# A change to a kernel

A Trainium2 kernel in raw Bass. Each change is traced through the code before it is run; then its result is given, and at the end why.

## The inputs

From the reference program:

~~~python
kernel_name = 'mk_seq_preln_d2_jaxref_r8_5cf0f2'
~~~

The reference program's inputs, by name, type and shape:

~~~text
L0_attn_x: float32 [1, 2048, 128]
L0_attn_w_qkv: float32 [384, 128]
L0_attn_w_out: float32 [128, 128]
L0_attn_gamma: float32 [128]
L0_attn_beta: float32 [128]
L0_ffn_W_r: float32 [128, 128]
L0_ffn_W_k: float32 [128, 128]
L0_ffn_W_v: float32 [128, 128]
L0_ffn_mu_r: float32 [128]
L0_ffn_mu_k: float32 [128]
L1_attn_Wq: float32 [128, 128]
L1_attn_Wk: float32 [128, 128]
L1_attn_Wv: float32 [128, 128]
L1_attn_Wp: float32 [128, 128]
L1_attn_bp: float32 [128]
L1_ffn_router_w: float32 [16, 128]
L1_ffn_correction_bias: float32 [16]
L1_ffn_gate_w: float32 [16, 128, 32]
L1_ffn_up_w: float32 [16, 128, 32]
L1_ffn_down_w: float32 [16, 32, 128]
L1_ffn_shared_gate_w: float32 [256, 128]
L1_ffn_shared_up_w: float32 [256, 128]
L1_ffn_shared_down_w: float32 [128, 256]
~~~

## The kernel

This version passes the check below. Parts that the changes do not touch are left out, as marked.

~~~python
from contextlib import ExitStack
import concourse.bass as bass
import numpy as np
from concourse import mybir
F32 = mybir.dt.float32
BF16 = mybir.dt.bfloat16
U32 = mybir.dt.uint32
ALU = mybir.AluOpType
ACT = mybir.ActivationFunctionType
AX = mybir.AxisListType
P = 128
T, C = 2048, 128
NT = T // P
H, HD = 16, 8
PAD = 16
CHUNK = 512
NC = T // CHUNK
TPC = CHUNK // P
EPS = 1e-5
HIGH, MID, LOW = range(3)
PAIRS = [(HIGH, HIGH), (HIGH, MID), (HIGH, LOW), (MID, HIGH), (MID, MID), (LOW, HIGH)]
RUNS = [[(0, 3, HIGH, 0), (3, 2, MID, 0), (5, 1, LOW, 0)], [(0, 3, HIGH, 1), (3, 2, HIGH, 1), (5, 1, HIGH, 0)]]
ROW_BIAS = HD * len(PAIRS)
ROW_MAX = ROW_BIAS + 3
ROW_PAD = ROW_MAX + 3
KR = 96
WK = PAD + T + PAD
HALF = 16
QB = P - 2 * HALF
NB = -(-T // QB)
G = 4
HG = H // G
VC = HD + 1
SECOND_HALF = (PAD + T // 2 - P) // QB + 1
ADD_LAG, STAT_LAG, NORM_LAG, TURN_LAG, KEEP_LAG = 3, 6, 7, 10, 9
FIRST_UNIT = list(range(0, 32, 2)) + list(range(1, 32, 2))
MASKED = -1e30
A_BANKS = (0, 1, 7)
LAST_BANKS = (4, 5, 0, 1)
E, TOPK, EG, TOPG, HE, HS = 16, 4, 4, 2, 32, 256
MT_R = E * HE // P
MT_S = HS // P
MT = MT_R + MT_S
EARLY = 14
MT_ORDER = list(range(MT_R, MT)) + list(range(MT_R))
class Count:
    def __init__(self, eng, sem, base=0):
        self.eng, self.sem, self.n = eng, sem, base
    def up(self, ins):
        ins.then_inc(self.sem, 1)
        self.n = self.n + 1
    def settle(self):
        self.eng.wait_ge(self.sem, self.n)
def build(nc, a, out):
    ctx = ExitStack()
    with ctx:
        def sb(name, shape, dt=F32):
            return ctx.enter_context(nc.sbuf_tensor(name, shape, dt))
        def sem(name):
            return ctx.enter_context(nc.semaphore(name))
        QA = sb("QA", [P, H, T], BF16)
        KA = sb("KA", [P, H, WK], BF16)
        X = sb("X", [P, NT, C])
        big = sb("big", [P, G * T])
        OT = big[:, :].rearrange("p (g n) -> p g n", g=G)
        q_parts = big[:, 0:3 * T // 2].bitcast(BF16).rearrange("p (i n) -> p i n", i=3)
        k_parts = big[:, 3 * T // 2:3 * (T + WK) // 2].bitcast(BF16).rearrange("p (i n) -> p i n", i=3)
        V = sb("V", [P, NB, H, VC])
        V1 = V[:, 0:NT, :, :]
        ring = sb("ring", [P, 8 * CHUNK + 64])
        PR = ring[:, 0:8 * CHUNK].rearrange("p (b n) -> p b n", b=8)
        XT = ring[:, 0:WK]
        xhat = ring[:, WK:WK + 2 * CHUNK].rearrange("p (b t c) -> p b t c", b=2, t=TPC)
        resid = ring[:, WK + 2 * CHUNK:WK + 4 * CHUNK].rearrange("p (b n) -> p b n", b=2)
        masked = ring[0:QB, 4 * CHUNK:8 * CHUNK].rearrange("p (b h n) -> p b h n", b=G, h=HG)
        vflat = V[:, :, :, :].rearrange("p a b c -> p (a b c)")
        mix = vflat[:, 0:6 * CHUNK].rearrange("p (b n) -> p b n", b=6)
        On = vflat[:, 0:2 * C].rearrange("p (b c) -> p b c", b=2)
        OnT = vflat[:, 2 * C:4 * C].rearrange("p (b c) -> p b c", b=2)
        wqkv = [sb("wqkv0", [P, 3 * C]), sb("wqkv1", [P, 3 * C])]
        wo = [sb("wo0", [P, C]), sb("wo1", [P, C])]
        wmix = sb("wmix", [P, 3, C])
        vecs = sb("vecs", [P, 6])
        GAMMA, BETA, MU_R, MU_K, OM_R, OM_K = (vecs[:, i:i + 1] for i in range(6))
        ident = sb("ident", [P, P])
        identb = sb("identb", [P, P], BF16)
        maskA = sb("maskA", [QB, P])
        maskB = sb("maskB", [P, HG, QB], BF16)
        bp = sb("bp", [P, C])
        half = sb("half", [P, TPC])
        stats = sb("stats", [P, TPC, 6])
        mv = sb("mv", [P, NT, 2])
        rs = sb("rs", [P, NT])
        rs1 = sb("rs1", [P, NT])
        tmp4 = sb("tmp4", [P, 3, NT])
        shift = rs1
        rawmax = sb("rawmax", [P, 2, 32])
        block_max = rawmax[0:QB, :, :].rearrange("p a b -> p (a b)")[:, 0:3 * H].rearrange("p (b h) -> p b h", b=3)
        rowmax = sb("rowmax", [P, 16])
        negres = sb("negres", [P, 16])
        mparts = sb("mparts", [P, P], BF16)
        zero16 = sb("zero16", [P, 16])
        minus_max = sb("minus_max", [P, 16])
        mrow = sb("mrow", [48, P], BF16)
        rz = sb("rz", [P, 2, H])
        qaf = QA[:, :, :].rearrange("p h n -> p (h n)").bitcast(F32)
        gate = qaf[:, 0:512]
        upw = qaf[:, 512:1024]
        down = qaf[:, 1024:1536].rearrange("p (m c) -> p m c", m=MT_R)
        sgate = qaf[:, 1536:1792]
        sup = qaf[:, 1792:2048]
        sdown = qaf[:, 2048:2304].rearrange("p (m c) -> p m c", m=MT_S)
        router = qaf[:, 2304:2320]
        cbias = qaf[:, 2320:2336]
        spread = qaf[:, 2336:2336 + 256].bitcast(BF16).rearrange("p (m n) -> p m n", m=MT_R)
        combT = qaf[:, 2600:2600 + T // 2].bitcast(BF16)
        silu = qaf[:, 3700:3700 + 2 * CHUNK].rearrange("p (b n) -> p b n", b=2)
        hid = qaf[:, 4800:4800 + 3 * MT * CHUNK].rearrange("p (b m n) -> p b m n", b=3, m=MT)
        kaf = KA[:, :, :].rearrange("p h n -> p (h n)").bitcast(F32)
        rt = kaf[:, 0:16 * NT * E].rearrange("p (b t e) -> p b t e", b=16, t=NT)
        pre = kaf[:, 10 * NT * E:16 * NT * E].rearrange("p (b t e) -> p b t e", b=3, t=NT)
        combp = kaf[:, 16 * NT * E:16 * NT * E + NT * 24].bitcast(BF16).rearrange("p (t i) -> p t i", t=NT)
        ps = ctx.enter_context(nc.psum_tensor("ps", [P, 8, CHUNK], F32))
        q_kept = nc.dram_tensor("q_kept", [3, HD, H, T], BF16).ap()
        k_kept = nc.dram_tensor("k_kept", [3, HD, H, WK], BF16).ap()
        x_d = a["x"].rearrange("(c t p) n -> c p t n", c=NC, p=P)
        out_d = out.rearrange("(c t p) n -> c p t n", c=NC, p=P)
        x_in = [sem(f"x_in{c}") for c in range(NC)]
        w_in = sem("w_in")
        w2_in = sem("w2_in")
        bp_added = sem("bp_added")
        ones_ready = sem("ones_ready")
        om_ready = sem("om_ready")
        x_ready = [None] + [sem(f"x_ready{n}") for n in (1, 2, 3)]
        stats_ready = [sem(f"stats_ready{n}") for n in range(4)]
        rstd_ready = [sem(f"rstd_ready{n}") for n in range(4)]
        xhat_ready = [sem(f"xhat_ready{n}") for n in range(4)]
        turned = [sem(f"turned{n}") for n in range(4)]
        xt_ready = [sem(f"xt_ready{n}") for n in range(4)]
        dve = sem("dve")
        pool = sem("pool")
        resid_in_x = sem("resid_in_x")
        L = range(2)
        qk_made = [sem(f"qk_made{n}") for n in L]
        high_ready = [sem(f"high_ready{n}") for n in L]
        resid_ready = [sem(f"resid_ready{n}") for n in L]
        mid_ready = [sem(f"mid_ready{n}") for n in L]
        low_ready = [sem(f"low_ready{n}") for n in L]
        v_made = [sem(f"v_made{n}") for n in L]
        v_ready = [sem(f"v_ready{n}") for n in L]
        parts_kept = [sem(f"parts_kept{n}") for n in L]
        rows_in = [sem(f"rows_in{n}") for n in L]
        first_in = sem("first_in")
        qk_in = [[sem(f"qk_in{n}_{g}") for g in range(G)] for n in L]
        zeroed = [sem(f"zeroed{n}") for n in L]
        a_made = [sem(f"a_made{n}") for n in L]
        a_read = [sem(f"a_read{n}") for n in L]
        mparts_ready = [sem(f"mparts_ready{n}") for n in L]
        mid_max = [sem(f"mid_max{n}") for n in L]
        rowmax_ready = sem("rowmax_ready")
        mt_made = [sem(f"mt_made{n}") for n in L]
        mrow_ready = [sem(f"mrow_ready{n}") for n in L]
        mrow_in = [sem(f"mrow_in{n}") for n in L]
        b_made = [sem(f"b_made{n}") for n in L]
        exp_done = [sem(f"exp_done{n}") for n in L]
        pv_done = [sem(f"pv_done{n}") for n in L]
        o_kept = [sem(f"o_kept{n}") for n in L]
        o_turned = [sem(f"o_turned{n}") for n in L]
        on_ready = [sem(f"on_ready{n}") for n in L]
        on_turned = [sem(f"on_turned{n}") for n in L]
        ont_ready = [sem(f"ont_ready{n}") for n in L]
        proj_made = [sem(f"proj_made{n}") for n in L]
        mixed = sem("mixed")
        rk_made = sem("rk_made")
        sig_ready = sem("sig_ready")
        relu_ready = sem("relu_ready")
        kact_ready = sem("kact_ready")
        vm_made = sem("vm_made")
        logits_made = sem("logits_made")
        scores_ready = sem("scores_ready")
        comb_ready = sem("comb_ready")
        comb_turned = sem("comb_turned")
        combT_ready = sem("combT_ready")
        g_made = sem("g_made")
        u_made = sem("u_made")
        silu_ready = sem("silu_ready")
        gu_ready = sem("gu_ready")
        cb_made = sem("cb_made")
        hid_ready = sem("hid_ready")
        down_made = sem("down_made")
        y_ready = sem("y_ready")
        stored = sem("stored")
        block = ctx.enter_context(nc.Block())
        def part(s, i, c):
            first = c * CHUNK + s * PAD
            return (q_parts, k_parts)[s][:, i, first:first + CHUNK]
        @block.sync
        def _(sp):
            def weight(dst, src, s=w_in):
                sp.dma_start(dst, src).then_inc(s, 16)
            sp.dma_start(X[:, 0:TPC, :], x_d[0]).then_inc(x_in[0], 16)
            weight(ident[:, :], a["ident"])
            weight(vecs[:, 0:4], a["vecs"])
            weight(wqkv[0][:, :], a["wqkv0"])
            for c in range(1, NC):
                sp.dma_start(X[:, c * TPC:(c + 1) * TPC, :], x_d[c]).then_inc(x_in[c], 16)
            weight(identb[:, :], a["identb"], w2_in)
            weight(maskA[:, :], a["maskA"], w2_in)
            weight(maskB[:, :, :], a["maskB"], w2_in)
            weight(wo[0][:, :], a["wo0"], w2_in)
            weight(wmix[:, :, :], a["wmix"], w2_in)
            weight(wqkv[1][:, :], a["wqkv1"], w2_in)
            weight(wo[1][:, :], a["wo1"], w2_in)
            weight(bp[:, :], a["bp_rows"], w2_in)
            def operands(n):
                if n == 1:
                    sp.wait_ge(b_made[0], NB * HG)
                    sp.wait_ge(mrow_in[0], 48 * NB)
                if n == 0:
                    sp.dma_start(QA[ROW_BIAS:ROW_BIAS + 3, :, :], a["ones"][:, :, 0:T]).then_inc(rows_in[n], 16)
                    sp.dma_start(QA[ROW_MAX:KR, :, :], a["zeros"][:, :, 0:T]).then_inc(rows_in[n], 16)
                    sp.dma_start(KA[ROW_PAD:KR, :, :], a["zeros"][0:KR - ROW_PAD]).then_inc(rows_in[n], 16)
                    sp.dma_start(KA[ROW_MAX:ROW_MAX + 3, :, :], a["ones"]).then_inc(rows_in[n], 16)
                else:
                    sp.dma_start(QA[ROW_MAX:ROW_MAX + 3, :, :], a["zeros"][0:3, :, 0:T]).then_inc(rows_in[n], 16)
                sp.dma_start(KA[ROW_BIAS:ROW_BIAS + 3, :, :], a[f"kbias{n}"]).then_inc(rows_in[n], 16)
                for c in range(NC):
                    for s in range(2):
                        sp.wait_ge(high_ready[n], 2 * c + s + 1)
                        sp.wait_ge(low_ready[n], 2 * c + s + 1)
                        first = c * CHUNK + (PAD if s and (c or n) else 0)
                        end = (c + 1) * CHUNK + (PAD if s else 0) + (PAD if s and c == NC - 1 and n == 0 else 0)
                        if n == 0 and c == 0 and s == 1:
                            sp.wait_ge(zeroed[0], 1)
                        kept, source = ((q_kept, q_parts), (k_kept, k_parts))[s]
                        sp.dma_start(kept[:, :, :, first:end].rearrange("i d h n -> (d h) i n"), source[:, :, first:end])\
                          .then_inc(parts_kept[n], 16)
                    if c == NC // 2 - 1:
                        sp.wait_ge(parts_kept[n], 16 * NC)
                        for i in range(len(PAIRS)):
                            load_pair(i, 0, slice(0, H if n == 0 else HG), qk_in[0][0] if n == 0 else first_in)
                if n == 0:
                    return
                sp.wait_ge(parts_kept[n], 2 * NC * 16)
# ... lines 245 to 259 left out
            def load_pair(i, half_, heads, loaded):
                q_cols = slice(half_ * T // 2, (half_ + 1) * T // 2)
                k_cols = (slice(0, PAD + T // 2), slice(PAD + T // 2, WK))[half_]
                rows = slice(HD * i, HD * (i + 1))
                sp.dma_start(QA[rows, heads, q_cols], q_kept[PAIRS[i][0], :, heads, q_cols]).then_inc(loaded, 16)
                sp.dma_start(KA[rows, heads, k_cols], k_kept[PAIRS[i][1], :, heads, k_cols]).then_inc(loaded, 16)
# ... lines 266 to 292 left out
        def _(pe):
            def turn_xhat(n, c, banks):
                pe.wait_ge(xhat_ready[n], c + 1)
                if c >= 2:
                    pe.wait_ge(xt_ready[n], c - 1)
                for i in range(TPC):
                    mm = pe.transpose(ps[:, banks[c % 2], i * P:(i + 1) * P], xhat[:, c % 2, i, :], ident[:, :])
                mm.then_inc(turned[n], 1)
            def qk(n, c):
                pe.wait_ge(xt_ready[2 * n], c + 1)
                for s in range(2):
                    if c >= 1:
                        pe.wait_ge(resid_ready[n], 2 * (c - 1) + s + 1)
                        pe.wait_ge(high_ready[n], 2 * (c - 1) + s + 1)
                    pe.matmul(ps[:, 2 + s, :], wqkv[n][:, s * C:(s + 1) * C],
                              XT[:, PAD + c * CHUNK:PAD + (c + 1) * CHUNK], start=True, stop=True).then_inc(qk_made[n], 1)
            def values(n, blocks):
                for b in blocks:
                    k = b // 4
                    if b % 4 == 0 and k >= 2:
                        pe.wait_ge(v_ready[n], k - 1)
                    first = b * QB if n == 0 else PAD + b * P
                    nk = min(P, WK - first)
                    mm = pe.matmul(ps[0:nk, 4 + k % 2, (b % 4) * P:(b % 4 + 1) * P], XT[:, first:first + nk],
                                   wqkv[n][:, 2 * C:3 * C], start=True, stop=True)
                    if b % 4 == 3 or b == (NB if n == 0 else NT) - 1:
                        mm.then_inc(v_made[n], 1)
# ... lines 320 to 381 left out
            def sums(t, g):
                nq, k = min(QB, T - t * QB), HG * t + g
                nk = min(P, WK - t * QB)
                pe.wait_ge(exp_done[0], k + 1)
                if g == 0 and t >= 2:
                    pe.wait_ge(o_kept[0], t - 1)
                for hh in range(HG):
                    mm = pe.matmul(ps[32 * hh:32 * hh + VC, 4 + t % 2, g * QB:g * QB + nq], V[0:nk, t, g * HG + hh, :],
                                   PR[0:nk, g, hh * QB:hh * QB + nq], start=True, stop=True, skip_group_check=True)
                mm.then_inc(pv_done[0], 1)
            LEAD = 4
            for i in range(NB + LEAD + 1):
                for g in range(G):
                    if i < NB:
                        a_scores(i, g)
                    if g == 3 and 1 <= i <= NB:
                        pe.wait_ge(mparts_ready[0], i)
                        if i >= 2:
                            pe.wait_ge(mrow_ready[0], i - 1)
                        pe.transpose(ps[:, 6, :].bitcast(BF16)[0:48, 0:QB], mparts[0:QB, 0:48],
                                     identb[0:QB, 0:QB]).then_inc(mt_made[0], 1)
                    if LEAD <= i < NB + LEAD:
                        b_scores(i - LEAD, g)
                    k = HG * (i - LEAD) + g - 1
                    if 0 <= k < HG * NB:
                        sums(k // HG, k % HG)
            pe.wait_ge(o_kept[0], NB)
            def receptance_keys(c):
                pe.wait_ge(mixed, 2 * c + 1)
                if c == 0:
                    pe.wait_ge(x_ready[1], NT)
                else:
                    pe.wait_ge(sig_ready, c)
                for i in range(TPC):
                    mm = pe.matmul(ps[:, 0, i * P:(i + 1) * P], mix[:, 0, i * P:(i + 1) * P], wmix[:, 0, :],
                                   start=True, stop=True)
                mm.then_inc(rk_made, 1)
                pe.wait_ge(mixed, 2 * c + 2)
                if c >= 1:
                    pe.wait_ge(relu_ready, c)
                pe.matmul(ps[:, 1, :], wmix[:, 1, :], mix[:, 1, :], start=True, stop=True).then_inc(rk_made, 1)
            for j in range(NT + TURN_LAG - TPC):
                project(0, j)
                if j >= TURN_LAG and (j - TURN_LAG) % TPC == 0:
                    turn_xhat(1, (j - TURN_LAG) // TPC, (6, 7))
            receptance_keys(0)
            turn_xhat(1, NC - 1, (6, 7))
            for c in range(NC + 2):
                if c < NC:
                    pe.wait_ge(kact_ready, c + 1)
                    if c >= 1:
                        pe.wait_ge(x_ready[2], c)
                    for i in range(TPC):
                        mm = pe.matmul(ps[:, 4, i * P:(i + 1) * P], mix[:, 3, i * P:(i + 1) * P], wmix[:, 2, :],
                                       start=True, stop=True)
                    mm.then_inc(vm_made, 1)
                if c + 1 < NC:
                    receptance_keys(c + 1)
                if 1 <= c <= NC:
                    turn_xhat(2, c - 1, (6, 7))
                if c >= 2:
                    qk(1, c - 2)
            pe.wait_ge(x_ready[2], NC)
            pe.wait_ge(low_ready[1], 2 * NC)
            def a_tile(u, g, k, hh, qt, half_, q0):
                n = u * 32 + k
                if not isinstance(n, int) or n >= 2:
                    pe.wait_ge(a_read[1], n - 1)
                h = g * HG + hh
                for i in range(2):
                    k0 = PAD + half_ * 1024 + i * CHUNK
                    mm = pe.matmul(ps[:, 2 * (k % 2) + i, :], QA[0:KR, h, bass.ds(q0 + qt * P, P)],
                                   KA[0:KR, h, k0:k0 + CHUNK], start=True, stop=True)
                mm.then_inc(a_made[1], 1)
            def b_tile(u, g, kt, hh, q0, last):
                n = (u * NT + kt) * HG + hh
                if last and hh >= 2 and kt == 0:
                    pe.wait_ge(a_read[1], NC * G * 32)
                elif last and kt >= 1:
                    pe.wait_ge(exp_done[1], n - 3)
                elif not isinstance(n, int) or n >= 2:
                    pe.wait_ge(exp_done[1], n - 1)
                h = g * HG + hh
                bank = LAST_BANKS[hh] if last else 4 + hh % 2
                pe.matmul(ps[:, bank, :], KA[0:KR, h, PAD + kt * P:PAD + (kt + 1) * P],
                          QA[0:KR, h, bass.ds(q0, CHUNK)], start=True, stop=True).then_inc(b_made[1], 1)
            def sum_tile(u, g, kt):
                pe.wait_ge(exp_done[1], (u * NT + kt + 1) * HG)
                if kt == 0:
                    pe.wait_ge(o_kept[1], u + 1)
                for hh in range(HG):
                    mm = pe.matmul(ps[32 * hh:32 * hh + VC, 6, :], V1[:, kt, g * HG + hh, :],
                                   PR[:, (kt % 2) * HG + hh, :], start=(kt == 0), stop=(kt == NT - 1),
                                   skip_group_check=True)
                mm.then_inc(pv_done[1], 1)
            def turn_maxima(u):
                pe.wait_ge(mparts_ready[1], u + 1)
                if not isinstance(u, int) or u >= 1:
                    pe.wait_ge(mrow_ready[1], u)
                pe.transpose(ps[:, 7, :].bitcast(BF16)[:, 0:P], mparts[:, :], identb[:, :]).then_inc(mt_made[1], 1)
            A_ALL = [(hh, qt, hf) for hh in range(HG) for qt in range(4) for hf in range(2)]
            AHEAD, TURN_AT = 8, 13
            def unit(qc, g, blocks, final=False):
                u = qc * G + g
                q0 = qc * CHUNK
                def a_next(k):
                    s = AHEAD + k
                    g2 = g + 1 + s // 32
                    over = g2 >= G
                    if final and over:
                        return
                    a_tile(u + 1 + s // 32, g2 % G, s % 32, *A_ALL[s % 32], q0 + (CHUNK if over else 0))
                for kt in blocks:
                    if kt == 0:
                        pe.wait_ge(mrow_in[1], 16 * HG * (u + 1))
                    last = final and g == G - 1
                    b_tile(u, g, kt, 0, q0, last)
                    b_tile(u, g, kt, 1, q0, last)
                    a_next(2 * kt)
                    a_next(2 * kt + 1)
                    b_tile(u, g, kt, 2, q0, last)
                    b_tile(u, g, kt, 3, q0, last)
                    if kt >= 1:
                        sum_tile(u, g, kt - 1)
                    elif not isinstance(u, int) or u >= 1:
                        sum_tile(u - 1, (g - 1) % G, NT - 1)
                    if kt == TURN_AT and not (final and g == G - 1):
                        turn_maxima(u + 1)
            pe.wait_ge(rows_in[1], 32)
            pe.wait_ge(first_in, 16 * 2 * len(PAIRS))
            for k, tile in enumerate(FIRST_UNIT):
                if k == 16:
                    pe.wait_ge(qk_in[1][0], 16 * 2 * len(PAIRS))
                a_tile(0, 0, k, *A_ALL[tile], 0)
                if k < NT:
                    values(1, [k])
            pe.wait_ge(v_ready[1], NT // 4)
            pe.wait_ge(xt_ready[2], NC)
            pe.wait_ge(ones_ready, 1)
            pe.wait_ge(qk_in[1][1], 16 * 6)
            for s in range(AHEAD):
                if s == 4:
                    turn_maxima(0)
                a_tile(1, 1, s, *A_ALL[s], 0)
            for g in range(2, G):
                pe.wait_ge(qk_in[1][g], 16 * 6)
            unit(0, 0, range(1))
            with pe.Fori(0, NC - 1) as qc:
                unit(qc, 0, range(1, NT))
                for g in range(1, G):
                    unit(qc, g, range(NT))
                unit(qc + 1, 0, range(1), False)
            unit(NC - 1, 0, range(1, NT), True)
            for g in range(1, G):
                unit(NC - 1, g, range(NT), True)
            sum_tile(NC * G - 1, G - 1, NT - 1)
            def gate_up(c, i):
                k, m = c * MT + i, MT_ORDER[i]
                cols = XT[:, PAD + c * CHUNK:PAD + (c + 1) * CHUNK]
                wg = gate[:, m * P:(m + 1) * P] if m < MT_R else sgate[:, (m - MT_R) * P:(m - MT_R + 1) * P]
                wu = upw[:, m * P:(m + 1) * P] if m < MT_R else sup[:, (m - MT_R) * P:(m - MT_R + 1) * P]
                if k >= 2:
                    pe.wait_ge(silu_ready, k - 1)
                pe.matmul(ps[:, k % 2, :], wg, cols, start=True, stop=True).then_inc(g_made, 1)
                if k >= 2:
                    pe.wait_ge(gu_ready, k - 1)
                pe.matmul(ps[:, 2 + k % 2, :], wu, cols, start=True, stop=True).then_inc(u_made, 1)
            def comb_rows(c, m):
                k = c * MT_R + m
                if k >= 2:
                    pe.wait_ge(hid_ready, k - 1)
                pe.matmul(ps[:, 4 + 2 * (k % 2), :], spread[:, m, :], combT[:, c * CHUNK:(c + 1) * CHUNK],
                          start=True, stop=True).then_inc(cb_made, 1)
            def down_proj(c):
                pe.wait_ge(hid_ready, (c + 1) * MT_R)
                if c >= 2:
                    pe.wait_ge(y_ready, c - 1)
                for i in range(TPC):
                    for m in range(MT):
                        wd = down[:, m, :] if m < MT_R else sdown[:, m - MT_R, :]
                        mm = pe.matmul(ps[:, 5 + 2 * (c % 2), i * P:(i + 1) * P], hid[:, c % 3, m, i * P:(i + 1) * P],
                                       wd, start=(m == 0), stop=(m == MT - 1))
                    if i == TPC - 1:
                        mm.then_inc(down_made, 1)
                    if c + 1 < NC:
                        comb_rows(c + 1, i)
            def logits(tiles):
                for j in tiles:
                    mm = pe.matmul(ps[:, 5, j * E:(j + 1) * E], XT[:, PAD + j * P:PAD + (j + 1) * P], router,
                                   start=True, stop=True)
                mm.then_inc(logits_made, 1)
            pe.wait_ge(o_kept[1], NC * G + 1)
            for j in range(NT + TURN_LAG - TPC):
                project(1, j)
                if j >= TURN_LAG and (j - TURN_LAG) % TPC == 0:
                    turn_xhat(3, (j - TURN_LAG) // TPC, (6, 7))
            pe.wait_ge(w_in, 16 * 12)
            pe.wait_ge(x_ready[3], NT)
            pe.wait_ge(xt_ready[3], NC - 1)
            logits(range(NT - TPC))
            gate_up(0, 0)
            gate_up(0, 1)
            turn_xhat(3, NC - 1, (6, 7))
            pe.wait_ge(xt_ready[3], NC)
            logits(range(NT - TPC, NT))
            for k in range(2, EARLY):
                gate_up(k // MT, k % MT)
            pe.wait_ge(comb_ready, 1)
            for j in range(NT):
                bank = ps[:, 6 + j // 8, :].bitcast(BF16)
                mm = pe.transpose(bank[0:48, j % 8 * P:(j % 8 + 1) * P], combp[:, j, :], identb[:, :])
            mm.then_inc(comb_turned, 1)
            pe.wait_ge(combT_ready, 2)
            for m in range(MT_R):
                comb_rows(0, m)
                k = EARLY + m
                gate_up(k // MT, k % MT)
            for c in range(NC):
                down_proj(c)
                if c == 0:
                    for i in range(MT):
                        gate_up(3, i)
        @block.scalar
        def _(act):
            def keep_xt(n, c, banks):
                act.wait_ge(turned[n], c + 1)
                dst = XT[:, PAD + c * CHUNK:PAD + (c + 1) * CHUNK]
                src = ps[:, banks[c % 2], :]
                if n == 0:
                    act.activation(dst, src, ACT.Identity, bias=BETA, scale=GAMMA).then_inc(xt_ready[n], 1)
                else:
                    act.activation(dst, src, ACT.Copy).then_inc(xt_ready[n], 1)
            def normalise(n, c):
                act.wait_ge(rstd_ready[n], c + 1)
                if c >= 2:
                    act.wait_ge(turned[n], c - 1)
                for i in range(TPC):
                    t = c * TPC + i
                    ins = act.activation(xhat[:, c % 2, i, :], X[:, t, :], ACT.Identity, bias=shift[:, t:t + 1],
                                         scale=rs[:, t:t + 1])
                ins.then_inc(xhat_ready[n], 1)
            def high_part(n, c, s):
                act.wait_ge(qk_made[n], 2 * c + s + 1)
                act.activation(part(s, HIGH, c), ps[:, 2 + s, :], ACT.Copy)\
                   .then_inc(high_ready[n], 1)
            def mid_part(n, c, s):
                act.wait_ge(resid_ready[n], 2 * c + s + 1)
                act.activation(part(s, MID, c), resid[:, s, :], ACT.Copy)\
                   .then_inc(mid_ready[n], 1)
            def split_parts(n, c):
                high_part(n, c, 0)
                high_part(n, c, 1)
                mid_part(n, c, 0)
                mid_part(n, c, 1)
            def keep_values(n, k):
                blocks = NB if n == 0 else NT
                act.wait_ge(v_made[n], k + 1)
                n4 = min(4, blocks - 4 * k)
                for b in range(4 * k, 4 * k + n4):
                    nk = min(P, WK - b * QB) if n == 0 else P
                    ins = act.activation(V[0:nk, b, :, 0:HD],
                                         ps[0:nk, 4 + k % 2, b % 4 * P:(b % 4 + 1) * P].rearrange("p (h d) -> p h d", h=H),
                                         ACT.Copy)
                ins.then_inc(v_ready[n], 1)
            act.wait_ge(w_in, 16 * 3)
            keep_xt(0, 0, (0, 1))
            keep_xt(0, 1, (0, 1))
            for c in range(NC):
                high_part(0, c, 0)
                high_part(0, c, 1)
                if c + 2 < NC:
                    keep_xt(0, c + 2, (0, 1))
                mid_part(0, c, 0)
                mid_part(0, c, 1)
            for k in range(-(-NB // 4)):
                keep_values(0, k)
            act.wait_ge(v_made[0], -(-NB // 4))
            act.wait_ge(low_ready[0], 2 * NC)
            act.wait_ge(parts_kept[0], 2 * NC * 16)
            def exps(t, g):
                act.wait_ge(b_made[0], t * HG + g + 1)
                if not isinstance(t, int) or t >= 1:
                    act.wait_ge(pv_done[0], t * HG + g - HG + 1)
                act.activation(PR[:, g, 0:HG * QB], ps[:, 2 + g % 2, 0:HG * QB], ACT.Exp, scale=HD ** -0.5)\
                   .then_inc(exp_done[0], 1)
            def keep_sums(t, par, nq=QB):
                act.wait_ge(pv_done[0], (t + 1) * HG)
                act.activation(OT[:, :, bass.ds(t * QB, nq)],
                               ps[:, 4 + par, 0:G * QB].rearrange("p (g n) -> p g n", g=G)[:, :, 0:nq],
                               ACT.Copy).then_inc(o_kept[0], 1)
            for g in range(G):
                exps(0, g)
            with act.Fori(1, NB - 1, 2) as t:
                for d in range(2):
                    exps(t + d, 0)
                    exps(t + d, 1)
                    keep_sums(t + (d - 1), d)
                    exps(t + d, 2)
                    exps(t + d, 3)
            exps(NB - 1, 0)
            exps(NB - 1, 1)
            keep_sums(NB - 2, NB % 2)
            exps(NB - 1, 2)
            exps(NB - 1, 3)
            keep_sums(NB - 1, (NB - 1) % 2, T - (NB - 1) * QB)
            def turn_back(n, j):
                act.wait_ge(on_turned[n], j + 1)
                if j >= 2:
                    act.wait_ge(proj_made[n], j - 1)
                act.activation(OnT[:, j % 2, :], ps[:, 2 + j % 2, 0:P], ACT.Copy).then_inc(ont_ready[n], 1)
            def gates(c):
                act.wait_ge(rk_made, 2 * c + 1)
                if c >= 1:
                    act.wait_ge(x_ready[2], c)
                act.activation(mix[:, 4, :], ps[:, 0, :], ACT.Sigmoid).then_inc(sig_ready, 1)
                act.wait_ge(rk_made, 2 * c + 2)
                if c >= 1:
                    act.wait_ge(kact_ready, c)
                act.activation(mix[:, 2, :], ps[:, 1, :], ACT.Relu).then_inc(relu_ready, 1)
            for j in range(NT + KEEP_LAG - TPC):
                if j < NT:
                    turn_back(0, j)
                if j >= NORM_LAG and (j - NORM_LAG) % TPC == 0 and j - NORM_LAG < NT:
                    normalise(1, (j - NORM_LAG) // TPC)
                if j >= KEEP_LAG and (j - KEEP_LAG) % TPC == 0:
                    keep_xt(1, (j - KEEP_LAG) // TPC, (6, 7))
            gates(0)
            keep_xt(1, NC - 1, (6, 7))
            for c in range(NC + 2):
                if 1 <= c < NC:
                    gates(c)
                if 1 <= c <= NC:
                    normalise(2, c - 1)
                    act.wait_ge(mixed, 2 * min(c + 1, NC))
                    keep_xt(2, c - 1, (6, 7))
                if c >= 2:
                    split_parts(1, c - 2)
            act.wait_ge(x_ready[2], NC)
            for k in range(NT // 4):
                keep_values(1, k)
            act.wait_ge(v_made[1], NT // 4)
            act.wait_ge(low_ready[1], 2 * NC)
            act.wait_ge(parts_kept[1], 2 * NC * 16)
            def exp_round(r, first=False, last=False):
                for b in range(8):
                    act.wait_ge(b_made[1], r * 8 + b + 1)
                    if b % 4 == 0 and not first:
                        act.wait_ge(pv_done[1], r * 2 + b // 4 - 1)
                    bank = LAST_BANKS[b % HG] if last else 4 + b % 2
                    act.activation(PR[:, b, :], ps[:, bank, :], ACT.Exp, scale=HD ** 0.5)\
                       .then_inc(exp_done[1], 1)
            exp_round(0, first=True)
            with act.Fori(1, (NC * G - 1) * NT // 2) as r:
                exp_round(r)
            with act.Fori((NC * G - 1) * NT // 2, NC * G * NT // 2) as r:
                exp_round(r, last=True)
            for j in range(NT + KEEP_LAG - TPC + 1):
                if j < NT:
                    turn_back(1, j)
                if j >= NORM_LAG and (j - NORM_LAG) % TPC == 0 and j - NORM_LAG < NT:
                    normalise(3, (j - NORM_LAG) // TPC)
                if j >= KEEP_LAG and (j - KEEP_LAG) % TPC == 0:
                    keep_xt(3, (j - KEEP_LAG) // TPC, (6, 7))
            act.wait_ge(logits_made, 2)
            act.activation(rt[:, 0, :, :], ps[:, 5, 0:NT * E].rearrange("p (t e) -> p t e", t=NT), ACT.Sigmoid)\
               .then_inc(scores_ready, 1)
            for k in range(NC * MT):
                act.wait_ge(g_made, k + 1)
                if k >= 2:
                    act.wait_ge(gu_ready, k - 1)
                act.activation(silu[:, k % 2, :], ps[:, k % 2, :], ACT.Silu).then_inc(silu_ready, 1)
                if k == EARLY - 1:
                    act.wait_ge(comb_turned, 1)
                    act.wait_ge(zeroed[1], 1)
                    for i in range(2):
                        act.activation(combT[0:48, i * 1024:(i + 1) * 1024], ps[0:48, 6 + i, :].bitcast(BF16),
                                       ACT.Copy).then_inc(combT_ready, 1)
        @block.vector
        def _(v):
            chain = Count(v, dve)
            def stat(n, c):
                t0 = c * TPC
                for i in range(TPC):
                    if n in (1, 3):
                        v.wait_ge(x_ready[n], t0 + i + 1)
                    chain.up(v.bn_stats(stats[:, i, :], X[:, t0 + i, :]))
                chain.settle()
                for i in range(TPC):
                    ins = v.bn_aggr(mv[:, t0 + i, :], stats[:, i, :])
                    if i < TPC - 1:
                        chain.up(ins)
                ins.then_inc(stats_ready[n], 1)
                v.wait_ge(stats_ready[n], c + 1)
                chain.settle()
            def normalise(n, c):
                v.wait_ge(rstd_ready[n], c + 1)
                if c >= 2:
                    v.wait_ge(turned[n], c - 1)
                for i in range(TPC):
                    t = c * TPC + i
                    ins = v.tensor_scalar(xhat[:, c % 2, i, :], X[:, t, :], mv[:, t, 0:1], rs[:, t:t + 1],
                                          ALU.subtract, ALU.mult)
                    if i < TPC - 1:
                        chain.up(ins)
                ins.then_inc(xhat_ready[n], 1)
            def left_by_high(n, c):
                for s in range(2):
                    k = 2 * c + s
                    v.wait_ge(high_ready[n], k + 1)
                    if c >= 1:
                        v.wait_ge(low_ready[n], k - 1)
                    v.tensor_tensor(resid[:, s, :], ps[:, 2 + s, :], part(s, HIGH, c), ALU.subtract).then_inc(resid_ready[n], 1)
            def left_by_mid(n, c):
                for s in range(2):
                    v.wait_ge(mid_ready[n], 2 * c + s + 1)
                    v.tensor_tensor(part(s, LOW, c), resid[:, s, :], part(s, MID, c), ALU.subtract)\
                     .then_inc(low_ready[n], 1)
# ... lines 799 to 804 left out
            def norm_and_stream(c):
                normalise(0, c)
                v.wait_ge(xhat_ready[0], c + 1)
                chain.settle()
                for i in range(TPC):
                    t = c * TPC + i
                    ins = v.tensor_scalar(X[:, t, :], X[:, t, :], tmp4[:, 1, t:t + 1], tmp4[:, 2, t:t + 1],
                                          ALU.mult, ALU.add)
                    if i < TPC - 1:
                        chain.up(ins)
                ins.then_inc(resid_in_x, 1)
# ... lines 816 to 824 left out
            def maxima(t, t3, copy=True):
                for g in range(G):
                    bank = ps[0:QB, A_BANKS[(t3 * G + g) % 3], :]
                    v.wait_ge(a_made[0], t * G + g + 1)
                    for hh in range(HG):
                        h = g * HG + hh
                        ins = v.tensor_tensor_reduce(masked[:, g, hh, :], bank[:, hh * P:(hh + 1) * P], maskA[:, :],
                                                     1.0, -3e38, ALU.add, ALU.max, block_max[:, t3, h:h + 1])
                    ins.then_inc(a_read[0], 1)
                    if g == 3 and copy:
                        keep_row(t - 1)
            def keep_row(t):
                v.wait_ge(mt_made[0], t + 1)
                if not isinstance(t, int) or t >= 1:
                    v.wait_ge(mrow_in[0], t * 48)
                v.tensor_copy(mrow[:, 0:QB], ps[:, 6, :].bitcast(BF16)[0:48, 0:QB]).then_inc(mrow_ready[0], 1)
# ... lines 841 to 844 left out
            def inverse_sums(n, j):
                v.wait_ge(o_turned[n], j + 1)
                bank = ps[:, j % 2, :].rearrange("p (h n) -> p h n", h=H)
                chain.up(v.reciprocal(rz[:, j % 2, :], bank[:, :, HD]))
            def normed(n, j):
                bank = ps[:, j % 2, :].rearrange("p (h n) -> p h n", h=H)
                chain.settle()
                if j >= 2:
                    v.wait_ge(on_turned[n], j - 1)
                v.tensor_tensor(On[:, j % 2, :].rearrange("p (h d) -> p h d", h=H), bank[:, :, 0:HD],
                                rz[:, j % 2, :].unsqueeze(2).to_broadcast([P, H, HD]), ALU.mult).then_inc(on_ready[n], 1)
            def add_proj(n, j):
                v.wait_ge(proj_made[n], j + 1)
                v.tensor_tensor(X[:, j, :], ps[:, 4 + j % 2, 0:P], X[:, j, :], ALU.add).then_inc(x_ready[2 * n + 1], 1)
# ... lines 859 to 869 left out
            def mix_tokens(c):
                x0 = PAD + c * CHUNK
                cur, prev = XT[:, x0:x0 + CHUNK], XT[:, x0 - 1:x0 - 1 + CHUNK]
                v.wait_ge(xt_ready[1], c + 1)
                for s, (mu, om) in enumerate(((MU_R, OM_R), (MU_K, OM_K))):
                    if c >= 1:
                        v.wait_ge(rk_made, 2 * c - 1 + s)
                    chain.up(v.tensor_scalar(mix[:, 5, :], prev, om, None, ALU.mult))
                    chain.settle()
                    v.scalar_tensor_tensor(out=mix[:, s, :], in0=cur, scalar=mu, in1=mix[:, 5, :],
                                           op0=ALU.mult, op1=ALU.add).then_inc(mixed, 1)
                    v.wait_ge(mixed, 2 * c + s + 1)
            def gate_values(c):
                v.wait_ge(sig_ready, c + 1)
                v.wait_ge(vm_made, c + 1)
                chain.up(v.tensor_tensor(mix[:, 5, :], ps[:, 4, :], mix[:, 4, :], ALU.mult))
                chain.settle()
                xc = X[:, c * TPC:(c + 1) * TPC, :].rearrange("p t c -> p (t c)")
                v.tensor_tensor(xc, mix[:, 5, :], xc, ALU.add).then_inc(x_ready[2], 1)
                v.wait_ge(x_ready[2], c + 1)
# ... lines 890 to 908 left out
            def reduce_tiles(u, par, tiles):
                for k in tiles:
                    v.wait_ge(a_made[1], u * 32 + k + 1)
                    v.tensor_reduce(rawmax[:, par, k:k + 1], ps[:, 2 * (k % 2):2 * (k % 2) + 2, :], AX.XY, ALU.max)\
                     .then_inc(a_read[1], 1)
            def unit_maxima(u, par):
                v.wait_ge(a_read[1], u * 32 + 32)
                halves = rawmax[:, par, :].rearrange("p (a b) -> p a b", b=2)
                v.tensor_reduce(rowmax[:, :], halves, AX.X, ALU.max).then_inc(rowmax_ready, 1)
            def keep_rows(u):
                v.wait_ge(mt_made[1], u + 1)
                if not isinstance(u, int) or u >= 1:
                    v.wait_ge(mrow_in[1], 16 * HG * u)
                v.tensor_copy(mrow[:, :], ps[:, 7, :].bitcast(BF16)[0:48, 0:P]).then_inc(mrow_ready[1], 1)
            def keep_unit(u, g, q0):
                v.wait_ge(pv_done[1], u * NT + NT)
                v.tensor_copy(OT[:, g, bass.ds(q0, CHUNK)], ps[:, 6, :]).then_inc(o_kept[1], 1)
            def reduce_unit(u, g, more=8):
                reduce_tiles(u + 1, (g + 1) % 2, range(10, 32))
                unit_maxima(u + 1, (g + 1) % 2)
                reduce_tiles(u + 2, g % 2, range(0, min(4, more)))
                keep_rows(u + 1)
                reduce_tiles(u + 2, g % 2, range(min(4, more), more))
# ... lines 932 to 966 left out
            S, SB, TOP, CMP, MASK, SEL, W, TMP = (rt[:, i] for i in range(8))
            TOP8 = TOP[:, :, 0:8]
            gv = lambda x: x.rearrange("p t (g e) -> p (t g) e", g=EG)
            GS = rt[:, 8].rearrange("p t e -> p (t e)")
            def do(ins):
                chain.up(ins)
                chain.settle()
            def small(i):
                return GS[:, 64 * i:64 * (i + 1)]
# ... lines 976 to 990 left out
            def hidden_units():
                k = hidden.n
                c, m = k // MT, MT_ORDER[k % MT]
                v.wait_ge(silu_ready, k + 1)
                v.wait_ge(u_made, k + 1)
                if c >= 3 and k % MT == 0:
                    v.wait_ge(down_made, c - 2)
                hidden.up(v.tensor_tensor(hid[:, c % 3, m, :], ps[:, 2 + k % 2, :], silu[:, k % 2, :], ALU.mult))
            def add_experts(c):
                v.wait_ge(down_made, c + 1)
                xc = X[:, c * TPC:(c + 1) * TPC, :].rearrange("p t c -> p (t c)")
                v.tensor_tensor(xc, ps[:, 5 + 2 * (c % 2), :], xc, ALU.add).then_inc(y_ready, 1)
            def wins(score, n, won, cmp):
                do(v.memset(won, 0.0))
                for d in range(1, n):
                    c = cmp[:, :, 0:n - d]
                    do(v.tensor_tensor(c, score[:, :, 0:n - d], score[:, :, d:n], ALU.is_ge))
                    chain.up(v.tensor_tensor(won[:, :, 0:n - d], won[:, :, 0:n - d], c, ALU.add))
                    chain.settle()
                    chain.up(v.scalar_tensor_tensor(out=won[:, :, d:n], in0=won[:, :, d:n], scalar=1.0, in1=c,
                                                    op0=ALU.add, op1=ALU.subtract))
                    hidden_units()
                    chain.settle()
# ... lines 1014 to 1057 left out
            def weight_units(c, beside=0):
                for i in range(MT_R):
                    v.wait_ge(cb_made, c * MT_R + i + 1)
                    v.wait_ge(gu_ready, c * MT + MT_S + i + 1)
                    h = hid[:, c % 3, i, :]
                    v.tensor_tensor(h, ps[:, 4 + 2 * (i % 2), :], h, ALU.mult).then_inc(hid_ready, 1)
                    if i < beside:
                        hidden_units()
            while hidden.n < EARLY:
                hidden_units()
            weight_units(0, MT_R)
# ... lines 1069 to 1078 left out
            def do(ins):
                chain.up(ins)
                chain.settle()
# ... lines 1082 to 1154 left out
def parts_of(x):
    bf = mybir.dt.np(BF16)
    left, got = np.asarray(x, np.float64), []
    for _ in range(3):
        p = left.astype(np.float32).astype(bf)
        got.append(p)
        left = left - p.astype(np.float64)
    return np.stack(got)
# ... lines 1163 to 1188 left out
def kernel(**inputs):
# ... lines 1190 to 1214 left out
    for name, v in arrays.items():
        v = _np.ascontiguousarray(v)
        given[f"in_{name}"] = v
        aps[name] = nc.dram_tensor(f"in_{name}", v.shape, _mybir.dt.from_np(v.dtype), kind="ExternalInput").ap()
    out = nc.dram_tensor("out", (T, C), _mybir.dt.from_np(_np.dtype("float32")), kind="ExternalOutput").ap()
# ... lines 1220 to 1223 left out
~~~

## The check

Each version is built for the chip and then run in the instruction-level simulator with its race detector on. The run must end, and the outputs must be finite and agree with the reference within bounds. A version can fail by a data race, a semaphore race, a deadlock, NaN or inf, wrong values, a read of memory that it has not written, or a refusal by the build. The simulator fills memory that was never written with NaN and refuses most reads of bytes that still belong to an earlier tile.

## Change 1, to the kernel above

~~~diff
--- before.py
+++ after.py
@@ -579,12 +579,10 @@
             pe.wait_ge(x_ready[3], NT)
             pe.wait_ge(xt_ready[3], NC - 1)
             logits(range(NT - TPC))
-            gate_up(0, 0)
-            gate_up(0, 1)
             turn_xhat(3, NC - 1, (6, 7))
             pe.wait_ge(xt_ready[3], NC)
             logits(range(NT - TPC, NT))
-            for k in range(2, EARLY):
+            for k in range(EARLY):
                 gate_up(k // MT, k % MT)
             pe.wait_ge(comb_ready, 1)
             for j in range(NT):
~~~

### Trace

1. The single hunk is on the tensor queue, in the final section. It removes `gate_up(0, 0)` and `gate_up(0, 1)` from between `logits(range(NT - TPC))` and `turn_xhat(3, NC - 1, (6, 7))`. It also widens `for k in range(2, EARLY)` to `range(EARLY)`. Touched: PSUM banks 0 to 3 (gate and up results), bank 5 (logits), bank 7 (last transposes), and semaphores `g_made`, `u_made`, `logits_made` and `turned[3]`.

2. Is every unit still issued once and in order? MT_R = 16*32/128 = 4, MT_S = 2, MT = 6, EARLY = 14. The new loop calls k = 0 as `gate_up(0, 0)`, k = 1 as `gate_up(0, 1)`, a middle k = 7 as `gate_up(1, 1)`, and k = 13 as `gate_up(2, 1)`. Then `k = EARLY + m` gives 14 to 17, and `gate_up(3, i)` gives 18 to 23. The total is 24 = NC*MT, the trip count of the scalar silu loop. `g_made` and `u_made` reach the same values in the same sequence.

3. Which waits travelled with the moved calls? For k = 0 and 1 both `if k >= 2` guards are false, so the calls hold no wait of their own. They relied on `w_in` at 192, `x_ready[3]` at 16 and `xt_ready[3]` at 3. All three still stand ahead of them, and `xt_ready[3]` at 4 is now added in front.

4. Could k = 0 and 1 write banks still being read? `gate_up(0, 0)` writes banks 0 and 2, `gate_up(0, 1)` banks 1 and 3. Earlier readers are `inverse_sums` and `normed` on `ps[:, j % 2, :]`, and `turn_back` on `ps[:, 2 + j % 2, 0:P]`. The body of `project` is left out, but `add_proj` increments `x_ready[3]` only after `proj_made[1]`, and that output follows the turned and normalised data for the tile. The kept wait `pe.wait_ge(x_ready[3], NT)` therefore covers all sixteen tiles.

5. Does `turn_xhat(3, 3, (6, 7))` now run too early? It waits for `xhat_ready[3]` at 4 and `xt_ready[3]` at 2. It writes bank 7, last used for c = 1. The scalar `keep_xt(3, 1)` increments `xt_ready[3]` to 2 after reading that bank. The removed gate matmuls supplied no ordering for bank 7, so this closes on that wait.

6. Bank 5 next. The first `logits` writes columns 0 to 191 and the second columns 192 to 255. The last other reader is `add_proj(1, 15)`, covered by `x_ready[3]` at 16. The scalar engine reads the bank only after `act.wait_ge(logits_made, 2)`. Both increments sit on the final matmul of their group, and the Trainium skill's tensor page states that matmuls complete in program order. Value 2 therefore means both groups have landed.

7. Can the later gate work close a cycle? Scalar order is `normalise(3, 3)`, `keep_xt(3, 3)`, the wait for `logits_made` at 2, the sigmoid, then silu k = 0 waiting for `g_made` at 1. The tensor queue reaches `logits_made` = 2 with no need of `g_made` or `silu_ready`. It then issues k = 0 and 1 freely. At k = 2 it wants `silu_ready` at 1 and `gu_ready` at 1. Silu 0 needs only `g_made` at 1; `hidden_units` for 0 needs `silu_ready` and `u_made` at 1.

8. Does the vector engine reach `hidden_units` before then? Its printed uses are in `wins` and in the `EARLY` loop; the opening of the routing is partly left out. A hidden unit needs `silu_ready`, which already came behind the second logits group on the scalar queue. A vector dependence of that group on a hidden unit would already be circular, so the move adds no such edge. At k = 13 the need is 12 completed units, as before.

9. Could the sigmoid's bank 5 read meet a gate write? The gate and up matmuls now issued beside it use banks 0 to 3. The comb transposes use banks 6 and 7 behind `comb_ready`, while bank 7's last `keep_xt` read is closed by `xt_ready[3]` at 4.

10. Operands: k = 0 and 1 read XT chunk 0 and the shared weights `sgate` and `sup`. Chunk 0 was written under `xt_ready[3]` = 1 and nothing printed rewrites it. The weights lie in the QA area behind the kept `w_in` wait. Shapes and start flags are unchanged.

11. The forecast is a pass, with some lost overlap. The riskiest new adjacency is the bank 7 transpose and second logits group following the first logits directly. It closes on `xt_ready[3]` at 2 inside `turn_xhat`, then on `pe.wait_ge(xt_ready[3], NC)`. The moved matmuls keep every former guard.

Verdict before the run: it passes the check (chance of passing: 96 in 100).

### Result

The version passed the check.

## Why change 1 passed

A near version deadlocked:

~~~text
DeadlockException: Deadlock detected!
simulate(): machine quiescent with 8 timeline(s) still parked — deadlock:
  The program has branches, so an instruction said to be still to come may never run.
  Core 0: DVE is stuck at I-9599 (TensorTensor, kernel.py:1061): gu_ready (Sem211) is 23 and must be >= 24. Everything found on this core that adds to it has run; DVE I-9573 (TensorTensor, kernel.py:996) is the last in program order.
  Core 0: ACT is stuck at I-7323 (EventSemaphore, just before kernel.py:750): g_made (Sem208) is 23 and must be >= 24. Everything found on this core that adds to it has run; PE I-6598 (Matmult, kernel.py:545) is the last in program order.
[cut]
~~~

From that version to this one:

~~~diff
--- before.py
+++ after.py
@@ -42,5 +42,5 @@
 MT_S = HS // P
 MT = MT_R + MT_S
-EARLY = 13
+EARLY = 14
 MT_ORDER = list(range(MT_R, MT)) + list(range(MT_R))
 class Count:
~~~

The move could most easily have broken the count of gate and up units. The sigmoid also had to be independent of them. The code gives MT = 6 and EARLY = 14. `for k in range(EARLY)` issues units 0 to 13, `k = EARLY + m` issues 14 to 17, and `gate_up(3, i)` issues 18 to 23. That makes 24 = NC * MT, the trip count of the scalar silu loop.

The near version has `EARLY = 13`. Its ranges are 0 to 12, 13 to 16 and 18 to 23, so unit 17 is never issued. That gives 23 increments of `g_made`, as the message prints: `g_made` is 23 and must be >= 24, with the scalar engine stuck. The vector queue's own `while hidden.n < EARLY` also stops one unit sooner, and the message prints that `gu_ready` is 23 and must be >= 24, with the vector engine stuck. The deciding rule comes from the code: the three ranges must join without a gap. `EARLY = 14` does that, because `gate_up(3, i)` starts at 18 whatever EARLY is.

The later issue of units 0 and 1 closes no cycle. The sigmoid waits for `logits_made` at 2, which needs no gate unit, and silu comes after it on that queue. Bank 7 stays guarded by `pe.wait_ge(xt_ready[n], c - 1)`, and banks 0 to 3 by the kept `pe.wait_ge(x_ready[3], NT)`.

The trace in hindsight. The forecast was right. Step 2 decided it: 14 + 4 + 6 = 24, recounted, and the near run confirms that one missing unit parks the machine. Steps 5 to 7 close bank 7, bank 5 and the scalar order.

Step 8 is false where it says "Its printed uses are in `wins` and in the `EARLY` loop". `weight_units` also prints `hidden_units()`, under `if i < beside`.

Step 4 rested on the left-out `project`, and step 8 on the partly left-out routing. The pass settles both doubts for the simulator only. A chip run is not run.

To carry over. When units are moved between issue loops that share a split constant, add up the index ranges of all the loops and compare the total with the consumer's trip count. Then check that the consumer's earlier waits need none of the moved units.
